# A change to a kernel

A Trainium2 kernel in raw Bass. Each change is traced through the code before it is run; then its result is given, and at the end why.

## The inputs

From the reference program:

~~~python
kernel_name = 'mk_prb_d2_jaxref_r8_1d0f7b'
~~~

The reference program's inputs, by name, type and shape:

~~~text
L0_attn_resid_pre: float32 [4, 256, 256]
L0_attn_W_Q: float32 [16, 256, 128]
L0_attn_W_K: float32 [16, 256, 128]
L0_attn_W_V: float32 [16, 256, 128]
L0_attn_W_O: float32 [16, 128, 256]
L0_attn_b_Q: float32 [16, 128]
L0_attn_b_K: float32 [16, 128]
L0_attn_b_V: float32 [16, 128]
L0_attn_b_O: float32 [256]
L0_ffn_w12: float32 [8, 256, 256]
L0_ffn_w3: float32 [8, 256, 128]
L0_ffn_router_w: float32 [8, 256]
L0_ffn_expert_bias: float32 [8]
L0_ffn_sw1: float32 [1024, 256]
L0_ffn_sw2: float32 [1024, 256]
L0_ffn_sw3: float32 [256, 1024]
L1_attn_W_qkv: float32 [8192, 256]
L1_attn_W_z: float32 [4096, 256]
L1_attn_W_b: float32 [32, 256]
L1_attn_W_a: float32 [32, 256]
L1_attn_conv_w: float32 [8192, 1, 4]
L1_attn_dt_bias: float32 [32]
L1_attn_A_log: float32 [32]
L1_attn_norm_w: float32 [128]
L1_attn_W_out: float32 [256, 4096]
L1_ffn_gate_w: float32 [256, 8]
L1_ffn_up_w: float32 [256, 1024]
L1_ffn_down_w: float32 [1024, 256]
L1_ffn_expert_weight: float32 [256, 256]
L1_ffn_ln_gamma: float32 [256]
L1_ffn_ln_beta: float32 [256]
~~~

## The kernel

This version passes the check below. Parts that the changes do not touch are left out, as marked.

~~~python
from contextlib import ExitStack
import numpy as np
import concourse.bass as bass
from concourse import mybir
F32 = mybir.dt.float32
BF16 = mybir.dt.bfloat16
I32 = mybir.dt.int32
ALU = mybir.AluOpType
ACT = mybir.ActivationFunctionType
X = mybir.AxisListType.X
P = 128
B, S, D = 4, 256, 256
T = B * S
NT = T // P
KT = D // P
HALF = T // 2
HEADS = 16
EXPERTS = 8
SCALE = 1.0 / float(np.sqrt(128.0))
# ... lines 20 to 22 left out
LEVELS = (2, 4, 8, 16, 32, 64)
# ... lines 24 to 34 left out
def layer0_phase(nc, x, xnT, acc, tables, cols_of, a, norm_w, comb_dram, psum, cleared):
    with ExitStack() as ctx:
# ... lines 37 to 78 left out
        front = ("st agg var std_ready rstd_ready xn turned copied copied_odd logits_ready exp_ready step comb_ready comb_turned "
                 "rows_ready ones_ready ones_stored rows_stored bias_done").split()
# ... lines 81 to 87 left out
        names = ("qk_ready", "v_ready", "gu_ready", "s_ready", "tr_ready", "pv_ready", "o_ready",
                 "rope_done", "rot_done", "v_done", "th_done", "gate_done", "h_done", "hc_done", "masked",
                 "max_done", "nb_done", "ab_done", "e_done", "w_done", "sum_done", "sume_done", "rs_done",
                 "wn_done", "wT_done", "z_done", "acc_done")
# ... lines 92 to 103 left out
        LAST = HEADS - 1
        def loop(engine, body):
# ... lines 106 to 110 left out
            body(HEADS // 2 - 1, 0, LAST - 1)
            body(HEADS // 2 - 1, 1, LAST)
        def after(j, slot, i):
            return None if isinstance(i, int) and i == LAST else (j + slot, 1 - slot, i + 1)
        OUT_BANK = (4, 5, 0, 1)
        @block.sync
        def _(sp):
# ... lines 118 to 144 left out
            sp.wait_ge(s["acc_done"], LAST * 4)
            for sem in (*fr.values(), *x_in, ident_in, tables_in, router_in, acc_in):
                sp.sem_clear(sem)
                cleared.append(sem.num)
        @block.tensor
        def _(pe):
# ... lines 151 to 155 left out
            def scores(i, b):
                pe.wait_ge(s["rot_done"], i * 4 + 3 + b // 2)
                if b < 2:
                    need(pe, s["acc_done"], (i - 1) * 4 + b + 1)
                else:
                    pe.wait_ge(s["masked"], i * 4 + b - 1)
                ps = psum[4 + b % 2]
                q, k = qT[:, 0, b * S:(b + 1) * S], qT[:, 1, b * S:(b + 1) * S]
                pe.matmul(ps[:, 0:2 * P], q[:, P:2 * P], k, start=True, stop=True)
                pe.matmul(ps[:, 2 * P:3 * P], q[:, 0:P], k[:, 0:P], start=True, stop=True).then_inc(s["s_ready"], 1)
# ... lines 166 to 189 left out
            def out(slot, i, n, nxt):
# ... lines 191 to 196 left out
                ps = psum[OUT_BANK[n]]
                for q in range(2):
                    t = 2 * n + q
                    pe.matmul(ps[:, q * D:(q + 1) * D], zT[:, t * P:(t + 1) * P], wide(slot, 0), start=True, stop=False)
                    last = pe.matmul(ps[:, q * D:(q + 1) * D], hidc[:, t * P:(t + 1) * P], wide(slot, 1),
# ... lines 202 to 206 left out
            def body(j, slot, i):
# ... lines 208 to 222 left out
                need(pe, s["acc_done"], i * 4)
# ... lines 224 to 266 left out
        def _(dve):
# ... lines 268 to 312 left out
            def add_out(i, n):
                dve.wait_ge(s["o_ready"], i * 4 + n + 1)
                need(dve, s["acc_done"], (i - 1) * 4 + n + 1)
# ... lines 316 to 318 left out
                dve.tensor_tensor(pair, pair, psum[OUT_BANK[n]][:, :].rearrange("p (q d) -> p q d", q=2),
                                  ALU.add).then_inc(s["acc_done"], 1)
            def body(j, slot, i):
# ... lines 322 to 338 left out
                if nxt:
                    nj, ns, ni = nxt
                    dve.wait_ge(w_ready[ns], nj * 32 + 32)
                    for n in range(4):
                        rope_tile(ns, ni, n)
# ... lines 344 to 430 left out
        def _(act):
            def tanh_half(i, h):
                act.wait_ge(s["gu_ready"], i * 2 + h + 1)
                act.activation(gate_th[:, h, :], psum[2 * h][:, :], ACT.Tanh, scale=0.5).then_inc(s["th_done"], 1)
            def exps(i, b):
# ... lines 436 to 440 left out
                act.activation(ex[:, b, 0:2 * P], ab[:, b, 0:2 * P], ACT.Exp, bias=nb[:, b, 0:1], scale=SCALE)
                act.activation(ex[:, b, 2 * P:3 * P], ab[:, b, 2 * P:3 * P], ACT.Exp, bias=nb[:, b, 1:2],
                               scale=SCALE).then_inc(s["e_done"], 1)
            def norm(i, b):
                act.wait_ge(s["rs_done"], i * 4 + b + 1)
                act.activation(wn[:, b, 0:2 * P], wts[:, b, 0:2 * P], ACT.Copy, scale=rsum[:, b, 0:1])
                act.activation(wn[:, b, 2 * P:3 * P], wts[:, b, 2 * P:3 * P], ACT.Copy,
                               scale=rsum[:, b, 1:2]).then_inc(s["wn_done"], 1)
            def turned(i, b):
                act.wait_ge(s["tr_ready"], i * 4 + b + 1)
                act.activation(wT[:, b % 2, :], psum[6][:, 0:3 * P], ACT.Copy).then_inc(s["wT_done"], 1)
            def copy_z(i, h):
                act.wait_ge(s["pv_ready"], i * 2 + h + 1)
                act.activation(zT[:, h * HALF:(h + 1) * HALF], psum[7][:, :], ACT.Copy).then_inc(s["z_done"], 1)
# ... lines 455 to 474 left out
            for h in range(2):
                act.wait_ge(fr["turned"], 2 * h + 1)
                act.activation(xnT[:, 0, h * HALF:(h + 1) * HALF], psum[4 + 2 * h][:, :], ACT.Copy).then_inc(fr["copied"], 1)
            act.wait_ge(fr["logits_ready"], 1)
            act.activation(r["den"][:, :, :], psum[7][:, 0:NT * EXPERTS].rearrange("p (t e) -> p t e", t=NT),
                           ACT.Exp, scale=-1.0).then_inc(fr["exp_ready"], 1)
            loop(act, body)
def layer1_phase(nc, xnT, acc, y, ident, tabs, a, norm_w, g_dram, psum, cleared):
    with ExitStack() as ctx:
# ... lines 484 to 488 left out
        pre = [m.sb(f"d_pre{k}", [P, B, S + 3]) for k in range(2)]
        sil = [m.sb(f"d_sil{c}", [P, B, S]) for c in range(4)]
# ... lines 491 to 527 left out
            we = e.sb("f_we", [P, KT, D])
            pos = e.sb("f_pos", [P, 2, HALF])
            hid = e.sb("f_hid", [P, 2, T])
            logits = e.sb("f_logits", [P, NT, EXPERTS])
            best = e.sb("f_best", [P, NT, EXPERTS])
            gain = e.sb("f_gain", [P, NT])
        f_y = [yT[v][:, :].rearrange("p (t d) -> p t d", d=D) for v in range(2)]
        UNITS = 8
        qk = [m.sb(f"d_qk{b}", [P, 3, P]) for b in range(B)]
        N = [m.sb(f"d_N{v}", [P, B, 3, P]) for v in range(2)]
        Nb = [m.sb(f"d_Nb{v}", [P, B, 2, P], BF16) for v in range(2)]
        V = [m.sb(f"d_V{v}", [P, B, 2, P]) for v in range(2)]
        Rb = [m.sb(f"d_Rb{v}", [P, B, P], BF16) for v in range(2)]
        Tm = [m.sb(f"d_T{v}", [P, 8, P], BF16) for v in range(2)]
        TT = [m.sb(f"d_TT{v}", [P, 8, P], BF16) for v in range(2)]
        Wv = [m.sb(f"d_W{v}", [P, B, 2, P]) for v in range(2)]
        Nh = [m.sb(f"d_Nh{v}", [P, B, 2, P], BF16) for v in range(2)]
        Nm = [m.sb(f"d_Nm{v}", [P, B, 2, P], BF16) for v in range(2)]
        Nl = Nb
        W0b = [m.sb(f"d_W0b{v}", [P, B, P], BF16) for v in range(2)]
        dWb = [m.sb(f"d_dWb{v}", [P, B, P], BF16) for v in range(2)]
        ysq = [Wv[v][:, :, :, :].rearrange("p b c d -> p (b c) d") for v in range(2)]
        early_names = ("n_st n_agg n_var n_std n_rstd n_xn n_turned n_copied n_copied_odd g_raw g_abs g_exp g_log g_bexp g_blog g_ones g_soft "
                       "g_sums g_turned g_stored g_neg g_ready b_ready up_ready pos_done hid_done down_done best_done gain_done "
                       "logits_done shared_done moe_ready fy_done f_st f_agg f_var f_std f_rstd unit_done gam_done bet_done added "
                       "ident_done first_done").split()
        ev = {n: m.sem(f"e_{n}") for n in early_names}
        fw_in = [m.sem(f"e_fw_in{k}") for k in range(4)]
        c_in = m.sem("e_c_in")
        c_late = m.sem("e_c_late")
        names = ("proj_ready z_ready ssq_ready vt_ready kk_ready t1_ready x_ready x_seen tn_ready ttn_ready "
# ... lines 559 to 565 stand in the diff
        wo_in = [m.sem(f"d_wo_in{k}") for k in range(2)]
        def cols(slot, o, n):
            return w[slot][:, o:o + n]
        OZ, OC = 4 * KT * P, 4 * KT * P + KT * 2 * P
        def left(a, lv):
            return a.rearrange("p n (g two w) -> p n two g w", two=2, w=lv)[:, :, 0]
        def right(a, lv):
            return a.rearrange("p n (g two w) -> p n two g w", two=2, w=lv)[:, :, 1]
        LAST = HEADS - 1
        OUT_BANK = (2, 3, 0, 1)
        def loop(engine, body, begun=0):
            for i in range(begun, HEADS):
                body(i // 2, i % 2, i)
        def after(j, slot, i):
            return None if isinstance(i, int) and i == LAST else (j + slot, 1 - slot, i + 1)
        w_dram = a["w1"]
        block = ctx.enter_context(nc.Block())
        @block.sync
        def _(sp):
            def body(j, slot, i):
                need(sp, s["z_ready"], (i - 1) * 4)
                if not (isinstance(i, int) and i == 0):
                    sp.dma_start(w[slot][:, :], w_dram[bass.ds(i, 1), :, 0:W1]).then_inc(w_in[slot], 16)
                need(sp, s["y_done"], (i - 1) * 4)
                for v in range(2):
                    row = g_dram[bass.ds(i * 2 + v, 1), :].rearrange("o (b t) -> o b t", b=B)
                    sp.dma_start(dec[slot][v][:, :, 0:2, :].rearrange("p b c t -> p b (c t)"),
                                 row.partition_broadcast(P)).then_inc(dec_in[slot], 16)
                    sp.dma_start(dec[slot][v][:, :, 2, :], row[:, :, P:S].partition_broadcast(P)).then_inc(dec_in[slot], 16)
                need(sp, s["out_ready"], (i - 1) * 4)
                sp.dma_start(wo[slot][:, :, :], w_dram[bass.ds(i, 1), :, W1:W1 + 2 * D].rearrange("o p (v d) -> o p v d", v=2)
                             ).then_inc(wo_in[slot], 16)
            def unit_weights(u):
                need(sp, ev["down_done"], u - 3)
                sp.dma_start(fw[u % 4][:, :], a["w2"][u]).then_inc(fw_in[u % 4], 16)
            for dst, src in ((wa[:, :, :], a["wa"]), (wbg[:, :, :], a["wbg"]), (gcols[:, :], a["gate_cols"])):
                sp.dma_start(dst, src).then_inc(c_in, 16)
            sp.dma_start(w[0][:, :], w_dram[0, :, 0:W1]).then_inc(w_in[0], 16)
            for u in range(4):
                unit_weights(u)
            for dst, src in ((we[:, :, :], a["expert_w"]), (gamma[:, :], a["ln_gamma"].unsqueeze(0).partition_broadcast(P)),
                             (beta[:, :], a["ln_beta"].unsqueeze(0).partition_broadcast(P))):
                sp.dma_start(dst, src).then_inc(c_late, 16)
            sp.wait_ge(ev["g_sums"], B)
            sp.dma_start(g_dram, G[:, :]).then_inc(ev["g_stored"], 16)
            sp.wait_ge(ev["g_stored"], 16)
            body(0, 0, 0)
            for u in range(4, UNITS):
                unit_weights(u)
            loop(sp, body, 1)
        @block.tensor
        def _(pe):
            def project(slot, i, c, h, parts=(0, 1)):
                bank = (2 * c + h) % 4
                if 0 not in parts:
                    pass
                elif c < 2:
                    need(pe, s["sz_done"], (i - 1) * 4 + bank + 1)
# ... lines 624 to 629 stand in the diff
                for k in parts:
                    last = pe.matmul(psum[bank][:, :], cols(slot, (c * KT + k) * P, P),
                                     xnT[:, k, h * HALF:(h + 1) * HALF], start=(k == 0), stop=(k == KT - 1))
                if 1 in parts:
                    last.then_inc(s["proj_ready"], 1)
            def project_z(slot, i, n, parts=(0, 1)):
                if 0 not in parts:
                    pass
                elif n < 2:
                    pe.wait_ge(s["pre_done"], i * 8 + 5 + n)
                    need(pe, s["acc_done"], (i - 2) * 4 + 3 + n)
                elif n == 2:
                    pe.wait_ge(s["kss_done"], i * 3 + 3)
                else:
                    pe.wait_ge(s["kss_done"], i * 3 + 2)
                if isinstance(i, int) and i == 0 and n >= 2:
                    pe.wait_ge(ev["fy_done"], 2 * n + 2)
                for q in parts:
                    t = 2 * n + q
                    for k in range(KT):
                        last = pe.matmul(psum[n][:, q * 2 * P:(q + 1) * 2 * P], xnT[:, k, t * P:(t + 1) * P],
                                         cols(slot, OZ + k * 2 * P, 2 * P), start=(k == 0), stop=(k == KT - 1))
                if 1 in parts:
                    last.then_inc(s["z_ready"], 1)
            def norms(i, c, h):
                pe.wait_ge(s["sq_done"], i * 2 + c + 1)
                pe.wait_ge(s["pre_done"], i * 8 + 7 + c)
                for t in range(4 * h, 4 * h + 4):
                    last = pe.matmul(psum[2 + c][:, t * 64:(t + 1) * 64], sq[c][:, t * P:(t + 1) * P], onesf[:, 0:64],
                                     start=True, stop=True)
                if h:
                    last.then_inc(s["ssq_ready"], 1)
            def turn_v(i):
                if isinstance(i, int) and i == 0:
                    pe.wait_ge(ev["shared_done"], 4)
                for v in range(2):
                    pe.wait_ge(s["sil_done"], i * 4 + 3 + v)
                    vf = sil[2 + v][:, :, :].rearrange("p b t -> p (b t)")
                    for h in range(2):
                        need(pe, s["y_done"], (i - 1) * 4 + 2 * v + h + 1)
# ... lines 670 to 673 left out
            def products(i, b):
# ... lines 675 to 680 left out
                kb, qb = (sil[c][:, b, :] for c in (1, 0))
# ... lines 682 to 685 left out
            def invert(i, fill, after_turn):
# ... lines 687 to 718 left out
                for li in range(len(LEVELS)):
# ... lines 720 to 722 left out
                    for f in fill[li][0]:
# ... lines 724 to 726 left out
                    for f in fill[li][1]:
                        f()
                grow(len(LEVELS) - 1, 1)
            def apply(i, v, c, a):
# ... lines 731 to 736 left out
                if k == 0:
                    pe.wait_ge(s["tt_done"], i * 12 + 11 + v)
                    pe.wait_ge(s["vb_done"], i * 4 + 2 * v + 1)
                elif k == 3:
                    pe.wait_ge(s["r2b_done"], i * 2 + v + 1)
                else:
                    pe.wait_ge(s["r_done"], i * 10 + 2 * (3 * c + a - 1) + v + 1)
# ... lines 744 to 747 left out
            def residual(i, v, c, a):
                if a == 0:
                    pe.wait_ge(s["w0_done"], i * 4 + 2 * c + v + 1)
                    pe.wait_ge(s["nm_done"], i * 2 + v + 1)
                    parts = ((Nh, W0b), (Nm, W0b))
                else:
                    pe.wait_ge(s["nl_done"], i * 2 + v + 1)
                    pe.wait_ge(s[f"dw_done{v}"], i * 2 + c + 1)
                    parts = ((Nl, W0b), (Nh, dWb), (Nm, dWb))
                for n, (coef, vec) in enumerate(parts):
                    for b in range(B):
                        last = pe.matmul(psum[5 + 2 * v][:, b * P:(b + 1) * P], coef[v][:, b, c, :], vec[v][:, b, :],
                                         start=(a == 0 and n == 0 and b == 0), stop=(a == 1 and n == 2), skip_group_check=True)
                last.then_inc(s["resid_ready"], 1)
            def link(i, v):
                pe.wait_ge(s[f"wup_done{v}"], i * 2 + 1)
                for b in range(B):
                    last = pe.matmul(psum[5 + 2 * v][:, b * P:(b + 1) * P], N[v][:, b, 1, :], Wv[v][:, b, 0, :],
                                     start=True, stop=True)
                last.then_inc(s["resid_ready"], 1)
            def outputs(i, slot, v, h):
                pe.wait_ge(s[f"wup_done{v}"], i * 2 + 2)
                pe.wait_ge(s["p_done"], i * 8 + 8)
                bank = 4 + 2 * v + h
                g = dec[slot][v]
                for q in range(2):
                    b = 2 * h + q
                    o = q * 2 * P
                    pe.matmul(psum[bank][:, o:o + P], g[:, b, 0, :], Wv[v][:, b, 0, :], start=True, stop=True)
                    pe.matmul(psum[bank][:, o + P:o + 2 * P], g[:, b, 1, :], Wv[v][:, b, 0, :], start=True, stop=False)
                    last = pe.matmul(psum[bank][:, o + P:o + 2 * P], g[:, b, 2, :], Wv[v][:, b, 1, :],
                                     start=False, stop=True)
                last.then_inc(s["o_ready"], 1)
            def turn_y(i, v, bank_read, count):
# ... lines 782 to 787 stand in the diff
                    last.then_inc(s["yt_ready"], 1)
            def project_out(j, slot, i, n, nxt=None):
                pe.wait_ge(wo_in[slot], j * 16 + 16)
                pe.wait_ge(s["yt_done"], i * 4 + 4)
                if n >= 2 and nxt:
                    pe.wait_ge(s["pre_done"], nxt[2] * 8 + 4 + n - 1)
                for q in range(2):
                    t = 2 * n + q
                    for v in range(2):
                        last = pe.matmul(psum[OUT_BANK[n]][:, q * D:(q + 1) * D], yT[v][:, t * P:(t + 1) * P],
                                         wo[slot][:, v, :], start=(v == 0), stop=(v == 1))
                last.then_inc(s["out_ready"], 1)
            def body(j, slot, i):
                nxt = after(j, slot, i)
                turn_v(i)
                project_z(slot, i, 2)
                pe.wait_ge(s["sil_done"], i * 4 + 2)
                products(i, 0)
                products(i, 1)
                project_z(slot, i, 3)
                products(i, 2)
                products(i, 3)
                fill = [([], []) for _ in LEVELS]
                after_turn = ([], [])
                if not (isinstance(i, int) and i == 0):
                    before = (j - 1 + slot, 1 - slot, i - 1)
                    read = (s["pre_done"], (i + 1) * 8) if nxt else (s["sz_done"], i * 4)
                    for v, (li, half) in enumerate(((1, 1), (2, 0))):
                        fill[li][half].append(lambda v=v: turn_y(i - 1, v, *read))
                    for n, (li, half) in enumerate(((3, 1), (4, 0), (4, 1), (5, 0))):
                        fill[li][half].append(lambda n=n: project_out(*before, n, nxt))
                between, inner, closing = ([[] for _ in range(6)] for _ in range(3))
                if nxt:
# ... lines 821 to 826 left out
                    after_turn[0].append(part(1, 0, 0))
                    fill[0][0].append(part(1, 0, 1))
                    fill[0][1].append(part(1, 1, 0))
                    fill[1][0].append(part(1, 1, 1))
                    for c, h, li, half in ((2, 0, 2, 1), (2, 1, 3, 0), (3, 0, 5, 1)):
                        fill[li][half].append(p(c, h))
# ... lines 833 to 839 left out
                invert(i, fill, after_turn)
# ... lines 841 to 860 left out
            def first_project(c, h):
                need(pe, s["pre_done"], 2 * (c - 1) + h + 1)
                for k in range(KT):
                    last = pe.matmul(psum[2 + h][:, :], cols(0, (c * KT + k) * P, P),
                                     xnT[:, k, h * HALF:(h + 1) * HALF], start=(k == 0), stop=(k == KT - 1))
                last.then_inc(s["proj_ready"], 1)
# ... lines 867 to 939 left out
                down(u - 1)
            down(UNITS - 1)
            for n in range(4):
                if n == 0:
                    pe.wait_ge(c_late, 48)
                if n < 2:
                    pe.wait_ge(ev["pos_done"], UNITS * 2 - 1 + n)
                else:
                    pe.wait_ge(s["kss_done"], 3)
                    pe.wait_ge(s["pre_done"], 8)
                for r in range(2):
                    t = 2 * n + r
                    for k in range(KT):
                        last = pe.matmul(psum[n][:, r * D:(r + 1) * D], xnT[:, k, t * P:(t + 1) * P], we[:, k, :],
                                         start=(k == 0), stop=(k == KT - 1))
                last.then_inc(ev["moe_ready"], 1)
            for n in range(2):
                pe.wait_ge(ev["fy_done"], 2 * n + 2)
                project_z(0, 0, n)
            loop(pe, body)
            pe.wait_ge(s["acc_done"], LAST * 4)
            for v in range(2):
                turn_y(LAST, v, s["acc_done"], (LAST - 1) * 4)
            for n in range(4):
                project_out(HEADS // 2 - 1, 1, LAST, n)
        @block.scalar
        def _(act):
            def conv_in(slot, i, c, halves=(0, 1), banks=(0, 1, 2, 3)):
                for h in halves:
                    act.wait_ge(s["proj_ready"], i * 8 + 2 * c + h + 1)
# ... lines 970 to 976 stand in the diff
                f = sil[c][:, :, :]
                act.activation(f, f, ACT.Silu).then_inc(s["sil_done"], 1)
            def square(i, c):
                act.wait_ge(s["sil_done"], i * 4 + c + 1)
                act.activation(sq[c][:, :], sil[c][:, :, :].rearrange("p b t -> p (b t)"), ACT.Square).then_inc(s["sq_done"], 1)
            def key_norm(i):
                act.wait_ge(s["kss_done"], i * 3 + 1)
                need(act, s["vb_done"], i * 4)
                act.activation(knorm[:, :], kss[:, :], ACT.Sqrt).then_inc(s["knorm_done"], 1)
            def silu_z(i, n):
                act.wait_ge(s["z_ready"], i * 4 + n + 1)
                need(act, s["y_done"], i * 4)
                act.activation(gated[n // 2][:, (n % 2) * 2:(n % 2) * 2 + 2, :],
                               psum[n][:, :].rearrange("p (q d) -> p q d", q=2), ACT.Silu).then_inc(s["sz_done"], 1)
            def copy_v(i, v):
                for h in range(2):
                    act.wait_ge(s["vt_ready"], i * 4 + 2 * v + h + 1)
                    act.activation(V[v][:, 2 * h:2 * h + 2, :, :],
                                   psum[4 + 2 * v + h][:, :].rearrange("p (b c d) -> p b c d", b=2, c=2),
                                   ACT.Copy).then_inc(s["v_done"], 1)
            def decays(i, slot, v, b):
                g = dec[slot][v]
                for c, (lo, hi) in enumerate(((0, 2), (2, 3))):
                    last = act.activation(g[:, b, lo:hi, :], g[:, b, lo:hi, :], ACT.Exp,
                                          bias=gcol[slot][:, 2 * b + c, v:v + 1])
                last.then_inc(s["gam_done"], 1)
            def copy_qk(i, b):
                act.wait_ge(s["kk_ready"], i * 4 + b + 1)
                need(act, s["p_done"], (i - 1) * 8 + 2 * b + 2)
                act.wait_ge(s["krec_done"], i * 2 + 1)
                ps = psum[5 + 2 * (b % 2)][:, 0:3 * P].rearrange("p (c t) -> p c t", c=3)
                act.activation(qk[b][:, 0:2, :], ps[:, 0:2, :], ACT.Copy, scale=krec[:, 2 * b:2 * b + 1])
                act.activation(qk[b][:, 2, :], ps[:, 2, :], ACT.Copy,
                               scale=krec[:, 2 * b + 1:2 * b + 2]).then_inc(s["qk_done"], 1)
            def invert(i, fill, start=()):
                for f in start:
                    f()
                for v in range(2):
                    act.wait_ge(s["n_done"], i * 8 + 7 + v)
                    act.activation(Nb[v][:, :, :, :], N[v][:, :, 0:3:2, :], ACT.Copy).then_inc(s["nb_done"], 1)
                    act.wait_ge(s["t1_ready"], i * 2 + v + 1)
                    act.activation(Tm[v][:, :, :], psum[5 + 2 * v][:, :].bitcast(BF16).rearrange("p (n t) -> p n t", n=8),
                                   ACT.Copy).then_inc(s["t_done"], 1)
                for li, lv in enumerate(LEVELS):
                    for v in range(2):
                        for f in fill[li][v]:
                            f()
                        if lv != LEVELS[-1]:
                            act.wait_ge(s["tn_ready"], i * 10 + 2 * li + v + 1)
                            act.activation(left(Tm[v][:, :, :], lv).rearrange("p n g w -> p (n g) w"),
                                           psum[5 + 2 * v][:, :].rearrange("p (a w) -> p a w", w=lv),
                                           ACT.Copy).then_inc(s["t_done"], 1)
                        act.wait_ge(s["ttn_ready"], i * 12 + 2 * li + v + 1)
                        act.activation(right(TT[v][:, :, :], lv).rearrange("p n g w -> p (n g) w"),
                                       psum[4 + 2 * v][:, :].rearrange("p (a w) -> p a w", w=lv),
                                       ACT.Copy).then_inc(s["tt_done"], 1)
            def high(i, v):
                act.wait_ge(s["diag_done"], i * 2 + v + 1)
                act.activation(Nh[v][:, :, :, :], N[v][:, :, 0:3:2, :], ACT.Copy).then_inc(s["nh_done"], 1)
            def first_w(i, v, c):
                act.wait_ge(s["apply_ready"], i * 12 + 6 * c + v + 1)
                act.activation(W0b[v][:, :, :], psum[4 + 2 * v][:, :].rearrange("p (b d) -> p b d", b=B),
                               ACT.Copy).then_inc(s["w0_done"], 1)
            def change(i, c):
                act.wait_ge(s["apply_ready"], i * 12 + 6 * c + 3)
                act.activation(dWb[0][:, :, :], psum[4][:, :].rearrange("p (b d) -> p b d", b=B),
                               ACT.Copy).then_inc(s["dw_done0"], 1)
            def update(i, c):
                act.wait_ge(s["apply_ready"], i * 12 + 6 * c + 5)
                act.activation(Wv[0][:, :, c, :], psum[4][:, :].rearrange("p (b d) -> p b d", b=B),
                               ACT.Copy).then_inc(s["wup_done0"], 1)
            def round_r2(i, v):
                act.wait_ge(s["r_done"], i * 10 + 4 + v + 1)
                act.activation(Rb[v][:, :, :], V[v][:, :, 1, :], ACT.Copy).then_inc(s["r2b_done"], 1)
            def square_y(i, v):
                act.wait_ge(s["y_done"], i * 4 + 2 * v + 2)
                act.activation(ysq[v], y[:, :, v * P:(v + 1) * P], ACT.Square).then_inc(s["ysq_done"], 1)
            def root_y(i):
                act.wait_ge(s["yssm_done"], i + 1)
                act.activation(yss[:, :, :], yss[:, :, :], ACT.Sqrt).then_inc(s["ystd_done"], 1)
            def copy_y(i, v):
                if i == 0:
                    act.wait_ge(ev["added"], v + 1)
                for h in range(2):
                    act.wait_ge(s["yt_ready"], i * 4 + 2 * v + h + 1)
                    act.activation(yT[v][:, h * HALF:(h + 1) * HALF], psum[2 * v + h][:, :], ACT.Copy,
                                   scale=norm_w).then_inc(s["yt_done"], 1)
            def batch_decays(i, slot, b):
                act.wait_ge(s["mask_done"], i * 2 + 2)
                act.wait_ge(s["col_done"], i + 1)
                for v in range(2):
                    decays(i, slot, v, b)
            def body(j, slot, i):
# ... lines 1070 to 1091 left out
                fill = [([], []) for _ in LEVELS]
                if nxt:
                    _, ns, ni = nxt
                    for c, h, li, half in ((0, 1, 0, 1), (1, 0, 1, 0), (1, 1, 1, 1), (2, 0, 3, 0), (2, 1, 3, 1)):
                        fill[li][half].append(lambda c=c, h=h: conv_in(ns, ni, c, (h,)))
                if not first:
                    for v, (li, h) in enumerate(((2, 0), (2, 1))):
                        fill[li][h].append(lambda v=v: copy_y(i - 1, v))
                for v in range(2):
                    fill[4][v].append(lambda v=v: high(i, v))
                if nxt:
                    fill[5][0].append(lambda: silu(ni, 0))
                    fill[5][1].append(lambda: silu(ni, 1))
                invert(i, fill, [lambda: conv_in(ns, ni, 0, (0,))] if nxt else ())
                for v in range(2):
                    first_w(i, v, 0)
                if nxt:
                    silu(ni, 2)
                    conv_in(ns, ni, 3, (0,))
                change(i, 0)
                if nxt:
                    conv_in(ns, ni, 3, (1,))
                    square(ni, 0)
                    square(ni, 1)
                update(i, 0)
                if nxt:
                    batch_decays(ni, ns, 0)
# ... lines 1119 to 1123 left out
                if nxt:
                    batch_decays(ni, ns, 1)
                update(i, 1)
                if nxt:
                    batch_decays(ni, ns, 2)
                    batch_decays(ni, ns, 3)
                    silu(ni, 3)
# ... lines 1131 to 1138 left out
            for k in (0, 2):
                act.wait_ge(ev["n_turned"], k + 1)
                act.activation(xnT[:, k % KT, (k // KT) * HALF:(k // KT + 1) * HALF], psum[k][:, :],
                               ACT.Copy).then_inc(ev["n_copied"], 1)
# ... lines 1143 to 1147 left out
            act.activation(ex[:, :], ex[:, :], ACT.Exp, scale=-1.0).then_inc(ev["g_exp"], 1)
# ... lines 1149 to 1151 left out
            act.activation(nlb[:, :, :], bg[:, :, 0:VH], ACT.Exp, scale=-1.0).then_inc(ev["g_bexp"], 1)
# ... lines 1153 to 1164 left out
            relu(2)
            conv_in(0, 0, 3, banks=twice)
            square(0, 0)
            relu(3)
            silu(0, 2)
            square(0, 1)
            relu(4)
            silu(0, 3)
            relu(5)
            relu(6)
            for b in range(2):
                batch_decays(0, 0, b)
            relu(7)
            for b in range(2, B):
                batch_decays(0, 0, b)
            act.wait_ge(ev["down_done"], UNITS)
            for n in range(4):
                act.activation(f_y[n // 2][:, 2 * (n % 2):2 * (n % 2) + 2, :], psum[4 + n][:, :].rearrange("p (q d) -> p q d", q=2),
                               ACT.Copy).then_inc(ev["shared_done"], 1)
            loop(act, body)
            for v in range(2):
                square_y(LAST, v)
            root_y(LAST)
            for v in range(2):
                copy_y(LAST, v)
        @block.vector
        def _(dve):
            def conv(slot, i, c, steps=(0, 1, 2)):
                for n in steps:
                    tap = 2 - n
                    if n:
# ... lines 1196 to 1203 stand in the diff
                dve.tensor_scalar(kss[:, :], psum[3][:, 0:HALF:64], 1e-24, None, ALU.max).then_inc(s["kss_done"], 1)
                dve.tensor_scalar(nkss[:, :], psum[3][:, 0:HALF:64], 1e-24, -1.0, ALU.max, ALU.mult).then_inc(s["kss_done"], 1)
                dve.tensor_scalar(qeps[slot][:, :], psum[2][:, 0:HALF:64], 1e-24, 1e-6, ALU.max, ALU.mult).then_inc(s["kss_done"], 1)
                dve.wait_ge(s["kss_done"], i * 3 + 1)
                need(dve, s["qk_done"], i * 4)
                dve.reciprocal(krec[:, :], kss[:, :]).then_inc(s["krec_done"], 1)
                dve.wait_ge(s["kss_done"], i * 3 + 2)
                dve.reciprocal(nkrec[:, :], nkss[:, :]).then_inc(s["krec_done"], 1)
            def matrices(i, slot, b):
                dve.wait_ge(s["kk_ready"], i * 4 + b + 1)
                dve.wait_ge(s["krec_done"], i * 2 + 2)
                ps = psum[4 + 2 * (b % 2)][:, 0:3 * P].rearrange("p (c t) -> p c t", c=3)
                for v in range(2):
                    dve.wait_ge(s["gam_done"], i * 8 + 2 * b + v + 1)
                    g = dec[slot][v]
                    dve.scalar_tensor_tensor(N[v][:, b, 0:2, :], ps[:, 0:2, :], nkrec[:, 2 * b:2 * b + 1], g[:, b, 0:2, :],
                                             ALU.mult, ALU.mult)
                    dve.scalar_tensor_tensor(N[v][:, b, 2, :], ps[:, 2, :], nkrec[:, 2 * b + 1:2 * b + 2], g[:, b, 2, :],
                                             ALU.mult, ALU.mult).then_inc(s["n_done"], 1)
            def invert(i, fill, begin):
                if isinstance(i, int) and i == 0:
                    dve.wait_ge(ev["ident_done"], 1 + 2 * len(LEVELS))
                for v in range(2):
                    dve.wait_ge(s["n_done"], i * 8 + 7 + v)
                    dve.wait_ge(s["plain_done"], i * 2 + v + 1)
                    dve.sem_inc(s["x_seen"])
                    odd = TT[v][:, :, 1::2].rearrange("p (b c) t -> p b c t", c=2)
                    pair = tabs["pair"].bitcast(I32)[:, 1::2]
                    dve.copy_predicated(odd, pair.unsqueeze(1).unsqueeze(1).broadcast_to([P, B, 2, P // 2]),
                                        N[v][:, :, 0:3:2, 1::2]).then_inc(s["tt1_done"], 1)
                for f in begin:
                    f()
                for li, lv in enumerate(LEVELS):
                    for v in range(2):
# ... lines 1238 to 1243 left out
                        for f in fill[li][v]:
# ... lines 1245 to 1247 left out
            def left_over(i, v, c, a):
                k = 2 * c + a + (1 if c else 0)
                dve.wait_ge(s["resid_ready"], i * 10 + 2 * k + v + 1)
                if c == 0 and a == 0:
                    dve.wait_ge(s["vb_done"], i * 4 + 2 * v + 2)
                dve.tensor_tensor(Rb[v][:, :, :], V[v][:, :, c, :], psum[5 + 2 * v][:, :].rearrange("p (b d) -> p b d", b=B),
                                  ALU.add).then_inc(s["r_done"], 1)
            def change(i, c):
                dve.wait_ge(s["apply_ready"], i * 12 + 6 * c + 4)
                dve.tensor_copy(dWb[1][:, :, :], psum[6][:, :].rearrange("p (b d) -> p b d", b=B)).then_inc(s["dw_done1"], 1)
            def update(i, c):
                dve.wait_ge(s["apply_ready"], i * 12 + 6 * c + 6)
                dve.tensor_copy(Wv[1][:, :, c, :], psum[6][:, :].rearrange("p (b d) -> p b d", b=B)).then_inc(s["wup_done1"], 1)
            def columns(j, slot, i):
                need(dve, s["gam_done"], (i - 1) * 8)
                dve.tensor_scalar(gcol[slot][:, :, :], col_g[:, :, bass.ds(i * 2, 2)], 1.0, None,
                                  ALU.mult).then_inc(s["col_done"], 1)
                dve.wait_ge(w_in[slot], j * 16 + 16)
            def add_out(i, n):
                dve.wait_ge(s["out_ready"], i * 4 + n + 1)
                need(dve, s["acc_done"], (i - 1) * 4 + n + 1)
# ... lines 1269 to 1271 left out
                dve.tensor_tensor(a, a, psum[OUT_BANK[n]][:, :].rearrange("p (q d) -> p q d", q=2),
                                  ALU.add).then_inc(s["acc_done"], 1)
            def gate_o(i, v, h):
# ... lines 1275 to 1277 left out
                dve.tensor_tensor(y[:, 4 * h:4 * h + 4, v * P:(v + 1) * P], gated[h][:, :, v * P:(v + 1) * P],
                                  psum[4 + 2 * v + h][:, :].rearrange("p (q d) -> p q d", q=4),
                                  ALU.mult).then_inc(s["y_done"], 1)
            def sum_y(i, v):
                dve.wait_ge(s["ysq_done"], i * 2 + v + 1)
                dve.tensor_reduce(yss[:, v, :], ysq[v], X, ALU.add).then_inc(s["yss_done"], 1)
            def mean_y(slot, i):
                dve.wait_ge(s["yss_done"], i * 2 + 2)
                dve.scalar_tensor_tensor(yss[:, :, :], yss[:, :, :], 1.0 / P, qeps[slot][:, :].unsqueeze(1).broadcast_to([P, 2, NT]),
                                         ALU.mult, ALU.add).then_inc(s["yssm_done"], 1)
# ... lines 1288 to 1290 left out
            def link(i, v):
                dve.wait_ge(s["resid_ready"], i * 10 + 4 + v + 1)
                v1 = V[v][:, :, 1, :]
                dve.tensor_tensor(v1, v1, psum[5 + 2 * v][:, :].rearrange("p (b d) -> p b d", b=B),
                                  ALU.add).then_inc(s["r_done"], 1)
# ... lines 1296 to 1303 left out
                dve.tensor_scalar(f_std[:, :], f_mv[:, :, 1], 1e-5, None, ALU.add).then_inc(ev["f_var"], 1)
            def f_inverse():
                dve.wait_ge(ev["f_std"], 1)
                dve.reciprocal(f_rstd[:, :], f_std[:, :]).then_inc(ev["f_rstd"], 1)
            def f_scale(tiles):
                dve.wait_ge(ev["f_rstd"], 1)
                for t in tiles:
                    f = f_y[t // 4][:, t % 4, :]
                    dve.tensor_scalar(f, f, f_mv[:, t, 0:1], f_rstd[:, t:t + 1], ALU.subtract,
                                      ALU.mult).then_inc(ev["unit_done"], 1)
            def body(j, slot, i):
                nxt = after(j, slot, i)
                dve.wait_ge(s["col_done"], i + 1)
                first = isinstance(i, int) and i == 0
                if first:
                    f_moments()
                else:
                    sum_y(i - 1, 0)
                matrices(i, slot, 0)
                matrices(i, slot, 1)
                if not first:
                    sum_y(i - 1, 1)
                    mean_y(1 - slot, i - 1)
                matrices(i, slot, 2)
                matrices(i, slot, 3)
                fill = [([], []) for _ in LEVELS]
                mid, end = [[] for _ in range(6)], [[] for _ in range(6)]
                begin = []
                if not first:
                    begin.append(lambda: inverse_y(i - 1))
                if nxt:
# ... lines 1335 to 1340 stand in the diff
                    fill[4][0].append(cv(2, 0))
                if not first:
                    for n, at in enumerate((fill[4][1], fill[5][0], fill[5][1], end[1])):
                        at.append(lambda n=n: add_out(i - 1, n))
                if nxt:
                    fill[4][1].append(cv(2, 1))
                    fill[5][1].insert(0, cv(2, 2))
                    end[3] = [lambda: guard(ns, ni)]
                if first:
                    begin.append(f_inverse)
                    for n, (li, h) in enumerate(((4, 0), (4, 1), (5, 0), (5, 1))):
                        fill[li][h].append(lambda n=n: f_scale((2 * n, 2 * n + 1)))
                invert(i, fill, begin)
                for c in range(2):
                    for a in range(3):
                        k = 3 * c + a
                        if a == 1:
                            change(i, c)
                        elif a == 2:
                            update(i, c)
                        for f in mid[k]:
                            f()
                        if a < 2:
                            for v in range(2):
                                left_over(i, v, c, a)
                        elif c == 0:
                            for v in range(2):
                                link(i, v)
                        for f in end[k]:
                            f()
# ... lines 1371 to 1455 left out
            for v in range(2):
                sum_y(LAST, v)
            mean_y(LAST % 2, LAST)
            inverse_y(LAST)
            for n in range(4):
                add_out(LAST, n)
        @block.gpsimd
        def _(pool):
            def mask(j, slot, i, v):
# ... lines 1465 to 1468 left out
                last.then_inc(s["mask_done"], 1)
            def conv(slot, i, c, steps):
                part = N[0][:, :, 0:3:2, :]
                for n in steps:
                    tap = 2 - n
                    pool.wait_ge(s["conv_step"], i * 12 + 3 * c + n)
                    if n == 0:
                        pool.wait_ge(s["nl_done"], i * 2)
                        pool.wait_ge(s["pre_done"], i * 8 + 2 * c + 2)
                    shifted = pre[c % 2][:, :, tap:tap + S].rearrange("p b (c t) -> p b c t", c=2)
                    pool.tensor_scalar(part, shifted, cols(slot, OC + 4 * c + tap, 1), None, ALU.mult).then_inc(s["tap_done"], 1)
                    pool.wait_ge(s["tap_done"], (i - 1) * 3 + n + 1)
                    f = sil[c][:, :, :].rearrange("p b (c t) -> p b c t", c=2)
                    pool.tensor_tensor(f, f, part, ALU.add).then_inc(s["conv_step"], 1)
            def scale_y(i, v):
                pool.wait_ge(s["yrs_done"], i + 1)
                yv = y[:, :, v * P:(v + 1) * P]
                pool.tensor_tensor(yv, yv, yrs[:, v, :].unsqueeze(2).broadcast_to([P, NT, P]), ALU.mult).then_inc(s["ysc_done"], 1)
# ... lines 1487 to 1492 left out
            def diagonal(i, v):
                pool.wait_ge(s["nb_done"], i * 2 + v + 1)
                pool.wait_ge(s["tt1_done"], i * 2 + v + 1)
                for c in (0, 2):
                    n = N[v][:, :, c, :]
                    last = pool.affine_select(n, n, pattern=[[0, B], [-1, P]], base=0, channel_multiplier=1,
                                              compare_op=ALU.not_equal, fill=-1.0)
                last.then_inc(s["diag_done"], 1)
            def middle(i, v):
                pool.wait_ge(s["nh_done"], i * 2 + v + 1)
                rest = N[v][:, :, 0:3:2, :]
                pool.tensor_tensor(rest, rest, Nh[v][:, :, :, :], ALU.subtract).then_inc(s["mid_done"], 1)
                pool.wait_ge(s["mid_done"], i * 2 + v + 1)
                pool.tensor_copy(Nm[v][:, :, :, :], rest).then_inc(s["nm_done"], 1)
            def lowest(i, v):
                pool.wait_ge(s["nm_done"], i * 2 + v + 1)
                pool.wait_ge(s["x_ready"], i * 12 + 2 * len(LEVELS) - 2 + v + 1)
                pool.tensor_tensor(Nl[v][:, :, :, :], N[v][:, :, 0:3:2, :], Nm[v][:, :, :, :],
                                   ALU.subtract).then_inc(s["nl_done"], 1)
            def body(j, slot, i):
# ... lines 1513 to 1521 left out
                scale = knorm[:, :].rearrange("p (b c) -> p b c", c=2).unsqueeze(3).broadcast_to([P, B, 2, P])
                for v in range(2):
                    pool.wait_ge(s["v_done"], i * 4 + 2 * v + 2)
                    pool.tensor_tensor(Rb[v][:, :, :], V[v][:, :, 0, :], scale[:, :, 0, :], ALU.mult).then_inc(s["vb_done"], 1)
                    pool.wait_ge(s["vb_done"], i * 4 + 2 * v + 1)
                    pool.tensor_tensor(V[v][:, :, :, :], V[v][:, :, :, :], scale, ALU.mult).then_inc(s["vb_done"], 1)
# ... lines 1528 to 1552 left out
            pool.memset(pre[0][:, :, 0:3], 0.0)
            pool.memset(pre[1][:, :, 0:3], 0.0).then_inc(ev["first_done"], 1)
# ... lines 1555 to 1562 left out
            for v in range(2):
                scale_y(LAST, v)
# ... lines 1565 to 1583 left out
        psum = [ctx.enter_context(nc.psum_tensor(f"bank{k}", [P, HALF], F32)) for k in range(8)]
# ... lines 1585 to 1615 left out
def _spans():
    at, out = 0, []
    for name, a in tables().items():
        out.append((name, (at, at + a.shape[1])))
# ... lines 1620 to 1622 left out
def lay_out(i):
# ... lines 1624 to 1627 left out
    for h in range(HEADS):
# ... lines 1629 to 1634 left out
        w0.append(np.concatenate([kt(i["L0_attn_W_Q"][h][:, half]), kt(i["L0_attn_W_K"][h][:, half]),
# ... lines 1636 to 1639 left out
    for h in range(HEADS):
        ch = [np.arange(o * P, (o + 1) * P) for o in (h, HEADS + h, 2 * HEADS + 2 * h, 2 * HEADS + 2 * h + 1)]
        v = slice(2 * h * P, (2 * h + 2) * P)
        w1.append(np.concatenate([kt(qkv[c].T) for c in ch] + [kt(z[v].T)] + [i["L1_attn_conv_w"][c, 0, :] for c in ch]
# ... lines 1644 to 1668 left out
~~~

## The check

Each version is built for the chip and then run in the instruction-level simulator with its race detector on. The run must end, and the outputs must be finite and agree with the reference within bounds. A version can fail by a data race, a semaphore race, a deadlock, NaN or inf, wrong values, a read of memory that it has not written, or a refusal by the build. The simulator fills memory that was never written with NaN and refuses most reads of bytes that still belong to an earlier tile.

## Change 1, to the kernel above

~~~diff
--- before.py
+++ after.py
@@ -559,7 +559,7 @@
                  "apply_ready resid_ready o_ready yt_ready out_ready pre_done sq_done knorm_done "
                  "v_done qk_done gam_done nb_done t_done tt_done w0_done r2b_done ysq_done ystd_done yrs_done yt_done "
                  "conv_step sil_done kss_done krec_done n_done p_done plain_done tt1_done xp_done sz_done "
-                 "r_done wup_done0 wup_done1 dw_done0 dw_done1 mid_done nh_done nm_done nl_done tap_done y_done yss_done yssm_done acc_done col_done mask_done diag_done vb_done ysc_done").split()
+                 "r_done wup_done0 wup_done1 dw_done0 dw_done1 mid_done nh_done nm_done nl_done tap_done tapped y_done yss_done yssm_done acc_done col_done mask_done diag_done vb_done ysc_done").split()
         s = {n: m.sem(f"d_{n}") for n in names}
         w_in = [m.sem(f"d_w_in{k}") for k in range(2)]
         dec_in = [m.sem(f"d_dec_in{k}") for k in range(2)]
@@ -624,6 +624,7 @@
                 else:
                     pe.wait_ge(s["pre_done"], i * 8 + bank + 1)
                     if c == 2:
+                        pe.wait_ge(s["tapped"], i * 2 + h + 1)
                         need(pe, s["yt_done"], (i - 2) * 4 + bank + 1)
                     else:
                         need(pe, s["acc_done"], (i - 2) * 4 + h + 1)
@@ -782,6 +783,8 @@
                 pe.wait_ge(s["ysc_done"], i * 2 + v + 1)
                 for h in range(2):
                     pe.wait_ge(bank_read, count + 2 * v + h + 1)
+                    if v == 0 and i < LAST - 1:
+                        pe.wait_ge(s["tapped"], (i + 2) * 2 + h + 1)
                     for q in range(4):
                         t = 4 * h + q
                         last = pe.transpose(psum[2 * v + h][:, q * P:(q + 1) * P], y[:, t, v * P:(v + 1) * P], ident)
@@ -970,7 +973,13 @@
                     ps = psum[banks[(2 * c + h) % 4]][:, :].rearrange("p (b t) -> p b t", b=2)
                     if h == 0:
                         need(act, s["conv_step"], i * 12 + 3 * (c - 1))
-                    act.activation(sil[c][:, 2 * h:2 * h + 2, :], ps, ACT.Copy, scale=cols(slot, OC + 4 * c + 3, 1))
+                    tap = act.activation(sil[c][:, 2 * h:2 * h + 2, :], ps, ACT.Copy, scale=cols(slot, OC + 4 * c + 3, 1))
+                    if c == 0:
+                        tap.then_inc(s["tapped"], 1)
+                    if c == 0 and i:
+                        continue
+                    if c == 1 and i and h == 0:
+                        act.wait_ge(s["pre_done"], i * 8 + 2)
                     act.activation(pre[c % 2][:, 2 * h:2 * h + 2, 3:], ps, ACT.Copy).then_inc(s["pre_done"], 1)
             def silu(i, c):
                 act.wait_ge(s["conv_step"], i * 12 + 3 * c + 3)
@@ -1196,8 +1205,15 @@
                         dve.wait_ge(s["conv_step"], i * 12 + 3 * c + n)
                     else:
                         dve.wait_ge(s["pre_done"], i * 8 + 2 * c + 2)
+                        if c == 0:
+                            dve.wait_ge(s["tapped"], i * 2 + 2)
                     dve.scalar_tensor_tensor(sil[c][:, :, :], pre[c % 2][:, :, tap:tap + S], cols(slot, OC + 4 * c + tap, 1),
                                              sil[c][:, :, :], ALU.mult, ALU.add).then_inc(s["conv_step"], 1)
+            def plain_in(i, h):
+                dve.wait_ge(s["proj_ready"], i * 8 + h + 1)
+                dve.wait_ge(s["conv_step"], i * 12)
+                dve.tensor_copy(pre[0][:, 2 * h:2 * h + 2, 3:],
+                                psum[h][:, :].rearrange("p (b t) -> p b t", b=2)).then_inc(s["pre_done"], 1)
             def guard(slot, i):
                 dve.wait_ge(s["ssq_ready"], i * 2 + 2)
                 need(dve, s["knorm_done"], i)
@@ -1335,6 +1351,8 @@
                     nj, ns, ni = nxt
                     cv = lambda c, *steps: (lambda: conv(ns, ni, c, steps))
                     begin.append(lambda: columns(nj, ns, ni))
+                    begin.append(lambda: plain_in(ni, 0))
+                    fill[0][0].append(lambda: plain_in(ni, 1))
                     for n, (li, h) in enumerate(((1, 0), (1, 1), (2, 0), (2, 1), (3, 0), (3, 1))):
                         fill[li][h].append(cv(n // 3, n % 3))
                 if nxt:
~~~

### Trace

1. The diff, hunk by hunk.
 - Names: adds semaphore `tapped`.
 - PE `project`, c == 2: adds a wait `tapped >= i*2+h+1` before banks 0 and 1 are written.
 - PE `turn_y`: for v == 0 and i < LAST-1, adds a wait `tapped >= (i+2)*2+h+1`.
 - ACT `conv_in`: the `sil[c]` copy of c == 0 increments `tapped`. For c == 0 and i > 0 the `pre[0]` copy is skipped. For c == 1, h == 0 and i > 0, a wait `pre_done >= i*8+2` is added.
 - DVE `conv`: for n == 0 and c == 0, adds a wait `tapped >= i*2+2`. New `plain_in` copies PSUM bank h into `pre[0]` and increments `pre_done`.
 - DVE body: `plain_in(ni, 0)` goes into `begin`, and `plain_in(ni, 1)` into `fill[0][0]`.

2. Types of `i`. `loop` in layer 1 is `for i in range(begun, HEADS)`, so every i is a Python int. `if c == 0 and i: continue` and `i < LAST - 1` are static. At i = 0, ACT keeps both copies, and `conv_in(0, 0, ...)` yields two `tapped` increments plus its `pre_done` increments.

3. Count of `tapped`. Each head gives 2, h = 0 then h = 1, all on ACT. Head i's values are 2i+1 and 2i+2. `project(i, c=2, h)` waits for 2i+h+1, which matches. The head-0 prologue is largely omitted, but `first_project` there has its own waits. If `conv_in(0, 0)` is called with each half once, the count is 2 after head 0.

4. Count of `pre_done`. Per head there are 8: c0 h0, c0 h1, c1 h0, and so on. For i > 0 the first two now come from DVE and the rest from ACT. Can increments from the two engines mix? ACT's c1 h0 waits for `pre_done >= 8i+2` before its increment. DVE's `plain_in(i, 0)` must not precede ACT's eighth increment of head i-1. `plain_in` waits `proj_ready >= 8i+1` and `conv_step >= 12i`. `conv_step` at 12i means that all convs of head i-1 are done, including c = 3, whose n = 0 step on either engine waits `pre_done >= (i-1)*8+8`. So the eighth increment has landed first, and the two ranges do not overlap.

5. WAR on `pre[0]`. `plain_in(ni, 0)` writes `pre[0][:, 0:2, 3:]`. The last readers are conv(c = 2) of head i-1, counted within `conv_step >= 12i`. This closes it for both halves. `pre[0]` for c = 2 is written by ACT after its h == 0 wait `conv_step >= 12i+3`, so all three c = 0 conv steps are over before the overwrite. ACT's wait covers both of DVE's `plain_in` writes too, as conv c0 waits `pre_done >= 8i+2`.

6. RAW. DVE conv c = 0 n = 0 reads `pre[0]`, written by the same engine, and waits `pre_done >= 8i+2`, which includes both `plain_in` increments. It also reads `sil[0]`, written by ACT. The old `pre_done` implied that by queue order; now `tapped >= 2i+2` does. Pool's conv c = 0, if any, waits `conv_step >= 12i+n` but for n == 0 only `pre_done`. Printed DVE fills send all of c = 0 and c = 1 to DVE (`cv(n // 3, n % 3)`), and c = 2 likewise, so Pool gets c = 3. The n = 1 and n = 2 steps follow through `conv_step`.

7. PSUM banks 0 and 1: does every later writer now wait on both readers? Readers are ACT (sil copy, `tapped`) and DVE (`pre_done` 8i+1, 8i+2).
 - `project` c = 2 (bank h) waits `pre_done >= 8i+h+1` and `tapped >= 2i+h+1`. Both are covered.
 - `turn_y(i-1, v = 0)` writes banks 0, 1 in fill (1, 1), with `read = (pre_done, (i+1)*8)`: waits (i+1)*8+h+1 and `tapped >= ((i-1)+2)*2+h+1 = 2(i+1)+h+1`. These are head i+1's reads, as needed. For i-1 = LAST-1 there is no nxt and no c0 projection of a next head, and the guard `i < LAST-1` is false. For i-1 = 13, tapped >= 31 and 32 are needed; head 15 supplies exactly 32.
 - v = 1 writes banks 2, 3, whose reader is ACT c = 1 alone, in queue order sil then pre. It closes.
 - `project_z` n < 2 waits `pre_done >= 8i+5+n`, after ACT c = 2. `project_out` n = 2, 3 writes banks 0, 1 with `pre_done >= 8(i+1)+5` or +6, which are the c = 2 reads by ACT.

8. Simultaneous reads of one bank. ACT's `sil[0]` copy and DVE's `plain_in` both read PSUM bank h, all 128 partitions. Each waits only `proj_ready >= 8i+h+1`. ACT further has `conv_step` for h == 0: `need(act, s["conv_step"], i*12 + 3*(c-1))` = 12i-3. DVE waits `conv_step >= 12i`. Does anything order one read against the other? ACT waits on nothing from DVE's `plain_in`. DVE's `plain_in` does not wait on `tapped`; only `conv` does, later. So for i = 1, bank 0: proj_ready reaches 9, then ACT activation and DVE tensor_copy may run together. The Trainium skill's PSUM page states that ScalarE and VectorE accesses to one bank × quadrant at once raise `PSUM_COLLISION`, read against read included, with wrong data.

9. Could an indirect order exist? ACT runs `conv_in(ni, 0, (0,))` as `start` of `invert`, before its Nb and Tm work for head i. DVE runs `plain_in(ni, 0)` in `begin`, after the two `copy_predicated` steps, which wait `n_done` and `plain_done`. `plain_done`'s producer is unseen. `inverse_y` and `columns` come between; `columns` needs `gam_done >= 8i`, ACT work of the body of head i-1, hence earlier than the ACT read. Thus no printed line orders ACT's h0 read before DVE's. For h = 1, ACT's `conv_in(.., 0, (1,))` is in `fill[0][1]`, which sits after ACT's `tt` copy of level 0 v = 0. DVE's `plain_in(ni, 1)` is in `fill[0][0]`, with level work of lines 1238 to 1243 omitted around it. Both wait on `proj_ready >= 8i+2`; again neither waits on the other. The overlap is open in both directions.

10. Does the check flag it? Its categories name a PSUM bank conflict among the data races. The passing code keeps engines off a shared bank: `matrices` reads banks 4 and 6, while `copy_qk` reads 5 and 7. The layer 0 ACT reads 4 and 6 likewise leave the others elsewhere. That layout suggests that same-bank reads by two engines were deliberately avoided.

11. Deadlock. ACT's c1 h0 in `fill[1][0]` waits for `plain_in(ni, 1)`, which DVE reaches in `fill[0][0]` and which needs PE part(1, 0, ·), named `after_turn[0]`-style for h = 1. PE's halves of c0 h1 lie in omitted lines 821 to 826, but they were already needed by ACT's `fill[0][1]`. DVE waits `conv_step >= 12i`, satisfied for i > 1 in the previous body by Pool's c = 3. `turn_y`'s new waits are met by ACT's `fill[0][1]` read, before PE's `fill[1][1]`. No cycle shows.

12. Operands: a VectorE copy from fp32 PSUM to fp32 SBUF with matching [P, 2, 256] shapes is legal. Forecast: values and counts hold, but the unordered ScalarE and VectorE reads of banks 0 and 1 from head 1 on are the fault expected first, as a PSUM bank conflict. The remaining doubt is whether the detector flags read against read.

Verdict before the run: it fails with a data race (chance of passing: 27 in 100).

### Result

The version failed with a data race.

~~~text
PsumBankConflict: PSUM bank conflict (core 0): DVE READ(bank0) and the earlier Activation READ(bank0) both use PSUM bank 0, partitions 0-31, and nothing orders them: the earlier instruction is Activation instruction #603 and engine DVE is only synchronized with Activation instructions through #595.
Prior Instruction I-14317 : ACT Activation wait:S[d_conv_step]>=9 out=[dt.float32@d_sil0_set:[[1024, 128], [1, 512]]] in=[dt.float32@bank0_set:[[512, 128], [1, 512]], 0, dt.float32@d_w1_set+1539:[[1552, 128], [1, 1]], 0] func=ActivationFunctionType.Copy  update:S[d_tapped]++1
Current Instruction I-17604 : DVE TensorCopy wait:S[d_conv_step]>=12 out=[dt.float32@d_pre0_set+3:[[1036, 128], [259, 2], [1, 256]]] in=[dt.float32@bank0_set:[[512, 128], [1, 512]]]  update:S[d_pre_done]++1
~~~

## Trying a fix

Step 8 found it: `d_tapped` Activation #603 and DVE's `plain_in` copy share bank0; DVE knows Activation only through #595. `plain_in` must wait for its half's `tapped`. ACT reads half 1 in `fill[0][1]`, so DVE's copy moves there.

~~~diff
--- before.py
+++ after.py
@@ -1212,4 +1212,5 @@
             def plain_in(i, h):
                 dve.wait_ge(s["proj_ready"], i * 8 + h + 1)
+                dve.wait_ge(s["tapped"], i * 2 + h + 1)
                 dve.wait_ge(s["conv_step"], i * 12)
                 dve.tensor_copy(pre[0][:, 2 * h:2 * h + 2, 3:],
@@ -1353,5 +1354,5 @@
                     begin.append(lambda: columns(nj, ns, ni))
                     begin.append(lambda: plain_in(ni, 0))
-                    fill[0][0].append(lambda: plain_in(ni, 1))
+                    fill[0][1].append(lambda: plain_in(ni, 1))
                     for n, (li, h) in enumerate(((1, 0), (1, 1), (2, 0), (2, 1), (3, 0), (3, 1))):
                         fill[li][h].append(cv(n // 3, n % 3))
~~~

Each DVE read of bank 0 or 1 now follows ACT's read of that half, with counts 2i+1 and 2i+2. ACT's first read precedes its inversion work, and the second lies in the matching slot, still ahead of the `pre_done` wait in `fill[1][0]`. The main risk is a circular wait through omitted PE or DVE level lines; a second hidden conflict is less likely, since later bank writers wait for both readers. Chance of passing: 82 in 100.

The patched version passed the check.

The pass confirms that the added `tapped` wait orders the two reads of banks 0 and 1; the patched version was not run on a chip. The patch cures the fault: it gives up the overlap of those two reads of one bank, and it puts DVE's second copy one slot later. Moving `plain_in(ni, 1)` to `fill[0][1]` guesses at left-out level work; no run tested it alone, so its need is not proven. In `conv`, the `tapped` wait after `plain_in` is now spare.

## Why change 1 failed

Two reads of one PSUM bank × quadrant by different engines need an order, as the Trainium skill's PSUM page states and the message confirms. A shared wait for the projection gives none, nor does a later `conv` wait. Before the change, ACT made both copies of each c = 0 bank, one after the other in its own queue.

A chip can be harmed too. That page measured ScalarE-read with VectorE-read on one bank × quadrant raising `PSUM_COLLISION`, mostly with wrong data, when the two overlap. Overlap of this pair on a chip is not run.

The trace in hindsight. Step 8 decided it, with step 9 finding no order.

Step 6: "for n == 0 only `pre_done`" is false: Pool waits `conv_step >= i * 12 + 3 * c + n` for every n, plus `nl_done` and `pre_done` at n = 0.

Step 9: "ACT work of the body of head i-1" is false: 8i covers heads 0 to i-1, and head i-1's decays are issued in body i-2, or before the loop for head 0.

Step 11: "which needs PE part(1, 0, ·)" is false: `plain_in(ni, 1)` waits for `proj_ready` = 8·ni + 2, the c = 0, h = 1 projection.

Step 10: "Its categories name a PSUM bank conflict among the data races" is false: the check's text names a data race and never mentions PSUM banks; only the message shows that a bank conflict counts as one. "The passing code keeps engines off a shared bank" is false too: `conv_in` on ACT and `guard` on DVE both read banks 2 and 3, and DVE's `add_out` reads banks 0 and 1; what such code needs is an order between the accesses. Step 10's motive was a guess; steps 3, 9 and 11 lean on left-out lines. The result settles step 12's doubt about read against read.

To carry over. When one of two accesses to a PSUM bank × quadrant moves to another engine, check that a wait or a chain of waits orders the two against each other, even if both are reads, and not only each against the TensorE write and the later consumer.
